# A change to a kernel

A Trainium2 kernel in raw Bass. Each change is traced through the code before it is run; then its result is given, and at the end why.

## The inputs

The reference program's inputs, by name, type and shape:

~~~text
x: float32 [4, 256, 256]
ctx_512: float32 [4, 256, 64]
L0_attn_Wv: float32 [256, 256]
L0_attn_Wg: float32 [256, 256]
L0_attn_bg: float32 [256]
L0_attn_Wq: float32 [256, 256]
L0_attn_bq: float32 [256]
L0_attn_Wo: float32 [256, 256]
L0_xattn_W_k: float32 [64, 64]
L0_xattn_b_k: float32 [64]
L0_xattn_ln_gamma: float32 [256]
L0_xattn_ln_beta: float32 [256]
L0_ffn_router_w: float32 [256, 8]
L0_ffn_gate_w: float32 [8, 256, 256]
L0_ffn_up_w: float32 [8, 256, 256]
L0_ffn_down_w: float32 [8, 256, 256]
L0_ffn_shared_gate_w: float32 [256, 256]
L0_ffn_shared_up_w: float32 [256, 256]
L0_ffn_shared_down_w: float32 [256, 256]
~~~

## The kernel

This version passes the check below. Parts that the changes do not touch are left out, as marked.

~~~python
from contextlib import ExitStack
import concourse.bass as bass
from concourse import mybir
from concourse.alu_op_type import AluOpType as ALU
ACT = mybir.ActivationFunctionType
AX = mybir.AxisListType
F32 = mybir.dt.float32
F32R = mybir.dt.float32r
BF16 = mybir.dt.bfloat16
U32 = mybir.dt.uint32
I32 = mybir.dt.int32
P = 128
LN_EPS = 1e-5
SIM_EPS = 1e-6
DECAY = 0.95
PE_ORDER = """
# ... lines 17 to 40 stand in the diff
    turned1_lo:1 memory:0 centre_kv:0 centre_kv:1 residual2:0 turned1_lo:2 memory:1 sim_stats:0
    turned1_lo:3 residual2:1 sim_scale:0 memory:2 residual3:0 sim_stats:1 residual2:2 sim_scale:1
    memory:3 turned3_lo:0 sim_stats:2 residual3:1 residual2:3 route:0 sim_scale:2 shared_hidden:0
    turned3_lo:1 sim_stats:3 residual3:2 route:1 sim_scale:3 destination:0 destination:1 residual3:3
    turned3_lo:2 shared_hidden:1 route:2 shared_add:0 turned3_lo:3 destination:2 route:3
    destination:3 shared_hidden:2 shared_add:1 slot_table:3 shared_hidden:3 shared_add:2
# ... lines 47 to 59 stand in the diff
        name, _, n = item.partition(":")
        yield name, int(n)
def decoder_kernel(nc, x, ctx_in, Wv, Wg, bg, Wq, bq, Wo, W_k, b_k, gamma, beta,
                   router_w, gate_w, up_w, down_w, sh_gate_w, sh_up_w, sh_down_w, out):
    B, S, D = x.shape
    C = ctx_in.shape[2]
    E = router_w.shape[1]
    KT = D // P
    TB = S // P
    NT = B * TB
    N = B * S
    NS = (N + E * (P - 1)) // P
# ... lines 72 to 80 left out
    TILE_RING = 2 * KT
# ... lines 82 to 86 left out
    with ExitStack() as ctx:
        def sb(name, shape, dt=F32):
            return ctx.enter_context(nc.sbuf_tensor(name, shape, dt))
        def bank(name):
            return ctx.enter_context(nc.psum_tensor(name, [P, 512], F32))
        def sem(name):
            return ctx.enter_context(nc.semaphore(name))
# ... lines 94 to 100 stand in the diff
        xT3_hi = sb("xT3_hi", [P, 2, KT, S], F32R)
        xT3_lo = sb("xT3_lo", [P, 2, KT, S], F32R)
# ... lines 103 to 110 stand in the diff
        dn_hi = sb("dn_hi", [P, E, KT, D], F32R)
        dn_lo = sb("dn_lo", [P, E, KT, D], F32R)
        kvT_all = sb("kvT_all", [C, B, S])
        kv_rows = sb("kv_rows", [P, B, KT, C])
        mixT = sb("mixT", [C, 2, S])
# ... lines 116 to 121 left out
        ez = sb("ez", [P, TB, S])
        hs = xn1
# ... lines 124 to 132 left out
        ident = sb("ident", [P, P])
        below = sb("below", [P, P], BF16)
        ones = sb("ones", [P, P], BF16)
        expo = sb("expo", [P, TB])
# ... lines 137 to 143 stand in the diff
        io_s = sb("io_s", [1, NS])
        bn = sb("bn", [P, 4, B, TB, 6])
        mv = sb("mv", [P, 4, B, TB, 2])
        vareps = sb("vareps", [P, 4, B, TB])
        rstd = sb("rstd", [P, 4, B, TB])
        shift = sb("shift", [P, 4, B, TB])
        eps_row = sb("eps_row", [P, B, TB])
        nmax = sb("nmax", [P, B, TB])
        ssum = sb("ssum", [P, B, TB])
        rsum = sb("rsum", [P, B, TB])
# ... lines 154 to 159 stand in the diff
        dest_f = sb("dest_f", [P, NT])
        dest = sb("dest", [P, NT], U32)
# ... lines 162 to 171 left out
        xg = xs
        xgT_hi, xgT_lo = xT1_hi[:, :, :, 0:P], xT1_lo[:, :, :, 0:P]
        hT_hi, hT_lo = xT1_hi[:, :, :, P:2 * P], xT1_lo[:, :, :, P:2 * P]
        rh = tg
        ry = tq[:, :, :, :].rearrange("p b k s -> p (b k) s")
        bT, bU, bG, bQ, bV, bO, bS, bM = [bank(n) for n in ("bT", "bU", "bG", "bQ", "bV", "bO", "bS", "bM")]
# ... lines 178 to 184 stand in the diff
        ps_kv = bS[:, :].rearrange("p (b k c) -> p b k c", b=B, c=C)
        spare = 2 * TB * E
# ... lines 187 to 191 left out
        psX, psH, psGU, psY = [psT, psS], [psU, psM], [bG, bQ], [psV, psO]
        x_in = [sem(f"x_in{b}") for b in range(B)]
        small_in = {n: sem(f"{n}_in") for n in ("wk", "ctx", "bk", "bias", "wo", "gamma", "beta", "rw", "shd")}
        stage_in = [sem(f"stage_in{r}") for r in range(RING)]
        unit_hi, proj_lo, unit_lo = sem("unit_hi"), sem("proj_lo"), sem("unit_lo")
        ident_raw, ident_made, below_raw, consts_made = sem("ident_raw"), sem("ident_made"), sem("below_raw"), sem("consts_made")
        dve_consts, rows_raw, rows_ready, pad_made = sem("dve_consts"), sem("rows_raw"), sem("rows_ready"), sem("pad_made")
        half_bias, rw_split = sem("half_bias"), sem("rw_split")
        KINDS = LN1, LN2, SIM, LN3 = range(4)
        bn_raw, stats, eps_added, rstd_made, negated, shift_made = ([sem(f"{n}{kind}") for kind in KINDS] for n in
                                                           ("bn_raw", "stats", "eps_added", "rstd_made", "negated", "shift_made"))
# ... lines 203 to 213 stand in the diff
                                               for n in ("ctx_t", "ctxT_made", "kv_done", "kvT_made"))
        kv_rows_done, kv_rows_made = sem("kv_rows_done"), sem("kv_rows_made")
        kv_mean_made, kv_centred, eps_row_made = sem("kv_mean_made"), [sem(f"kv_centred{h}") for h in range(2)], sem("eps_row_made")
# ... lines 217 to 223 stand in the diff
        down_done, y_made = sem("down_done"), sem("y_made")
        added = [sem(f"added{r}") for r in range(TILE_RING)]
# ... lines 226 to 232 stand in the diff
                      (rows(down_w[e]), dn_hi[:, e], dn_lo[:, e])]
        SHARED_LO = 2
# ... lines 235 to 240 left out
        def pad_regions(queue, engine, first, last):
# ... lines 242 to 244 left out
            for e in range(first, last):
                queue.dma_start(x_sorted[bass.ds(count[e - first] + e * REGION, P), :], pad[:, :]).then_inc(padded, 16)
        block = ctx.enter_context(nc.Block())
        @block.sync
        def _(sp):
            def load_x(b):
                sp.dma_start(res[:, b * TB:(b + 1) * TB, :], x[b].rearrange("(t p) d -> p t d", p=P)).then_inc(x_in[b], 16)
# ... lines 252 to 260 left out
            def load(name, dst, src, scattered_words=False):
                sp.dma_start(dst, src, allow_slow_non_contiguous=scattered_words).then_inc(small_in[name], 16)
# ... lines 263 to 278 left out
            sp.wait_ge(pad_made, 1)
            sp.dma_start(x_sorted[E * REGION:E * REGION + P, :], pad[:, :]).then_inc(padded, 16)
            for n in range(PROJ, len(units)):
                load_unit(n)
# ... lines 283 to 289 stand in the diff
            pad_regions(sp, mybir.EngineType.SP, 0, E // 2)
            def first_rows(s, n):
                _, values = nc.values_load_multi_w_load_instructions(
                    tr[0:1, bass.ds(s, n)], engines=[mybir.EngineType.SP], min_val=0, max_val=E * REGION,
                    skip_runtime_bounds_check_because="slot_table's rows start a tile of a region or the padding behind them")
                return values
            def load_rows(r, row):
                sp.dma_start(xg[:, r, :], x_sorted[bass.ds(row, P), :]).then_inc(xg_in[r], 16)
            sp.wait_ge(table_made, 1)
# ... lines 299 to 304 stand in the diff
                store_base(b)
            with sp.Fori(0, NS // TILE_RING - 1) as i:
                row = first_rows(i * TILE_RING + TILE_RING, TILE_RING)
                for q in range(TILE_RING):
                    sp.wait_ge(tx_done, i * TILE_RING + (q + 1))
                    sp.wait_ge(tid_made, i * TILE_RING + (q + 1))
                    load_rows(q, row[q])
            row = first_rows(NS - NS % TILE_RING, NS % TILE_RING)
            for q in range(NS % TILE_RING):
                sp.wait_ge(tx_done, NS - NS % TILE_RING - TILE_RING + q + 1)
                sp.wait_ge(tid_made, NS - NS % TILE_RING - TILE_RING + q + 1)
                load_rows(q, row[q])
        @block.gpsimd
        def _(pool):
            g = nc.gpsimd
            g.memset(ident[:, :], 0.0).then_inc(ident_raw, 1)
            g.memset(expo[:, :], -0.5).then_inc(ident_raw, 1)
# ... lines 322 to 331 left out
            g.iota(xs[:, :, D:D + 1].bitcast(U32), [[P, NT], [1, 1]], 0, 1, True).then_inc(rows_ready, 1)
# ... lines 333 to 335 left out
            def sim_eps(b):
                pool.wait_ge(stats[LN2], b + 1)
                g.tensor_scalar(eps_row[:, b, :], mv[:, LN2, b, :, 1], SIM_EPS / SIM_SCALE ** 2, LN_EPS * SIM_EPS / SIM_SCALE ** 2,
                                ALU.mult, ALU.add).then_inc(eps_row_made, 1)
            def rsqrt(kind, b):
                pool.wait_ge(stats[kind], b + 1)
                if kind == SIM:
                    pool.wait_ge(eps_row_made, b + 1)
                    g.tensor_tensor(vareps[:, kind, b, :], mv[:, kind, b, :, 1], eps_row[:, b, :], ALU.add).then_inc(eps_added[kind], 1)
                else:
                    g.tensor_scalar(vareps[:, kind, b, :], mv[:, kind, b, :, 1], LN_EPS, None, ALU.add).then_inc(eps_added[kind], 1)
                if kind != SIM and (kind, b) != (LN1, 0):
                    g.tensor_scalar(shift[:, kind, b, :], mv[:, kind, b, :, 0], -1.0, None, ALU.mult).then_inc(negated[kind], 1)
                pool.wait_ge(eps_added[kind], b + 1)
                g.tensor_tensor(rstd[:, kind, b, :], vareps[:, kind, b, :], expo[:, :], ALU.pow).then_inc(rstd_made[kind], 1)
                if kind != SIM and (kind, b) != (LN1, 0):
                    pool.wait_ge(negated[kind], b + 1 if kind != LN1 else b)
# ... lines 353 to 372 stand in the diff
            def weight_lo(n):
                pool.wait_ge(unit_hi, n + 1)
                g.tensor_tensor(units[n][2], stage[:, n % RING], f32(units[n][1]), ALU.subtract).then_inc(unit_lo, 1)
# ... lines 376 to 383 stand in the diff
                pool.wait_ge(tid_made, s + 1)
                pool.wait_ge(y_made, s + 1)
                g.indirect_dma_start(out_rows, bass.IndirectOffsetOnAxis(tid[:, s:s + 1], 0), ry[:, s % TILE_RING, :], None,
                                     bounds_check=N - 1, oob_is_err=False, compute_op=ALU.add).then_inc(added[s % TILE_RING], 16)
            pool.wait_ge(base_out, 16 * B)
            for s in range(NS):
                add_rows(s)
            for r in range(TILE_RING):
                pool.wait_ge(added[r], 16 * ((NS - r + TILE_RING - 1) // TILE_RING))
        @block.scalar
        def _(act):
            a = nc.scalar
            def normalise(kind, b, dst, made):
                act.wait_ge(shift_made[kind], b + 1 if kind != LN1 else b)
                for i in range(TB):
                    last = a.activation(dst[:, i, :], res[:, b * TB + i, :], ACT.Identity, bias=shift[:, kind, b, i:i + 1],
                                        scale=rstd[:, kind, b, i:i + 1])
                last.then_inc(sm[made], 1)
            def norm1(b):
                if b == 1:
                    act.wait_ge(sm["xn1_made"], 1)
# ... lines 405 to 415 stand in the diff
            def turned_wk(_):
                act.wait_ge(wk_t, 1)
                a.copy(wkT[:, :], bM[0:C, 0:C]).then_inc(wkT_made, 1)
            def turned_ctx(h):
                act.wait_ge(ctx_t[h], 1)
                if h == 0:
                    act.wait_ge(rows_ready, 1)
                a.copy(xs[0:C, 2 * h:2 * h + 2, 0:S], (psO, psS)[h][0:C]).then_inc(ctxT_made[h], 1)
            def kv_bias(h):
                act.wait_ge(kv_done[h], 1)
                act.wait_ge(small_in["bk"], 16)
                for i in range(2):
                    last = a.activation(kvT(2 * h + i), (psU, psM)[h][0:C, i, :], ACT.Identity, bias=bk[:, :],
                                        accum_out=kv_sum[:, 2 * h + i:2 * h + i + 1])
                last.then_inc(kvT_made[h], 1)
            def turned_kv(_):
                act.wait_ge(kv_rows_done, 1)
                a.copy(kv_rows[:, :, :, :], ps_kv).then_inc(kv_rows_made, 1)
            def mixed(b):
# ... lines 435 to 438 left out
            def turned1_hi(b):
# ... lines 440 to 449 left out
            def gate_tanh(b):
# ... lines 451 to 455 left out
                last.then_inc(sm["tg_made"], 1)
            def query_tanh(b):
# ... lines 458 to 462 left out
                last.then_inc(sm["tq_made"], 1)
            def turned2(b):
# ... lines 465 to 467 left out
                a.copy(xT2[:, b % 2], psU).then_inc(sm["xT2_made"], 1)
            def softmax_exp(b):
                act.wait_ge(sm["z_made"], b + 1)
                if b >= 1:
                    act.wait_ge(sm["x3_made"], b * TB)
                for i in range(TB):
                    last = a.activation(ez[:, i, :], z[:, i, :], ACT.Exp, bias=nmax[:, b, i:i + 1],
                                        scale=-1.0, accum_out=ssum[:, b, i:i + 1])
                last.then_inc(sm["exp_made"], 1)
# ... lines 477 to 504 stand in the diff
                    halve_biases()
                    halved = True
                if (name, n) == ("shared_tanh", B - 1):
# ... lines 508 to 511 left out
            def rows_hi(s, r, reused):
# ... lines 513 to 515 left out
                a.copy(xgT_hi[:, r], psX[r][:, :, 0:P]).then_inc(xg_hi_made, 1)
            def tile_tanh(s, r, reused):
# ... lines 518 to 524 stand in the diff
                    act.wait_ge(down_done, s - 1)
                a.copy(hT_hi[:, r], psH[r][:, :, 0:P]).then_inc(hT_hi_made, 1)
            def result(s, r, q, n):
# ... lines 528 to 534 stand in the diff
            rows_hi(2, 0, True)
            for s in range(NS + 1):
                if s + 1 < NS:
                    tile_tanh(s + 1, (s + 1) % 2, s + 1 >= 2)
                if s == NS - 1:
# ... lines 540 to 547 left out
        def _(dve):
# ... lines 549 to 554 left out
            v.memset(pad[:, D:D + 1].bitcast(U32), NOWHERE).then_inc(pad_made, 1)
            def statistics(kind, b, tile, updated=None):
                for i in range(TB):
                    if updated:
                        dve.wait_ge(sm[updated], b * TB + i + 1)
                    v.bn_stats(bn[:, kind, b, i, :], tile(i)).then_inc(bn_raw[kind], 1)
                for i in range(TB):
                    dve.wait_ge(bn_raw[kind], b * TB + i + 1)
                    last = v.bn_aggr(mv[:, kind, b, i, :], bn[:, kind, b, i, :])
                last.then_inc(stats[kind], 1)
# ... lines 565 to 567 left out
            def norm1(b):
# ... lines 569 to 573 left out
            def weight_lo(n):
# ... lines 575 to 581 left out
                v.tensor_tensor(xT3_lo[:, b % 2], psM, f32(xT3_hi[:, b % 2]), ALU.subtract).then_inc(sm["xT3_lo_made"], 1)
# ... lines 583 to 600 left out
                    v.scalar_tensor_tensor(res[:, t, :], psO[:, i, :], MEM_SCALE, res[:, t, :], ALU.mult, ALU.add).then_inc(sm["x2_made"], 1)
# ... lines 602 to 612 left out
            def sim_scale(b):
# ... lines 614 to 616 left out
                dve.wait_ge(rstd_made[SIM], b + 1)
# ... lines 618 to 622 left out
                if b >= 1:
                    dve.wait_ge(sm["exp_made"], b)
                for i in range(TB):
                    last = v.tensor_tensor_reduce(z[:, i, :], psS[:, i, :], bet[:, :], -1.0, LARGE, ALU.add, ALU.min,
                                                  nmax[:, b, i:i + 1])
                last.then_inc(sm["z_made"], 1)
            def residual3(b):
# ... lines 630 to 640 stand in the diff
                v.tensor_reduce(mx[:, b, :], ps_lg, AX.X, ALU.max).then_inc(sm["mx_made"], 1)
                dve.wait_ge(sm["mx_made"], n)
# ... lines 643 to 645 left out
                last.then_inc(sm["cand_made"], 1)
                dve.wait_ge(sm["cand_made"], n)
                v.tensor_reduce(idx[:, :], ps_lg, AX.X, ALU.min).then_inc(sm["idx_made"], 1)
                dve.wait_ge(sm["idx_made"], n)
                v.tensor_tensor(onehot[:, b * TB:(b + 1) * TB, :], ps_lg, idx[:, :].unsqueeze(2).to_broadcast([P, TB, E]),
                                ALU.is_equal).then_inc(sm["onehot_made"], 1)
            def destination(b):
                n = b + 1
                tiles = slice(b * TB, (b + 1) * TB)
# ... lines 655 to 657 left out
                v.tensor_tensor(ps_rank, ps_rank, io_reg[:, :, :], ALU.add).then_inc(sm["row_made"], 1)
                dve.wait_ge(sm["row_made"], n)
                v.tensor_tensor(row_e[:, :, :], ps_rank, onehot[:, tiles, :], ALU.mult).then_inc(sm["row_picked"], 1)
                dve.wait_ge(sm["row_picked"], n)
                v.tensor_reduce(dest_f[:, tiles], row_e[:, :, :], AX.X, ALU.add).then_inc(sm["dest_summed"], 1)
                dve.wait_ge(sm["dest_summed"], n)
                v.tensor_copy(dest[:, tiles], dest_f[:, tiles]).then_inc(sm["dest_made"], 1)
            def slot_table(_):
                step = [0]
                dve.wait_ge(sm["rank_done"], B)
# ... lines 668 to 678 left out
                link(v.tensor_tensor(cmp_s[:, :, :], cmp_s[:, :, :], ntile.unsqueeze(1).to_broadcast([1, NS, E]), ALU.mult))
                link(v.tensor_reduce(preceding[:, :], cmp_s[:, :, :], AX.X, ALU.add))
                link(v.tensor_tensor(offset, tile_s, preceding[:, :], ALU.subtract))
                link(v.tensor_scalar(tr_f[:, :], offset, float(P), None, ALU.mult))
# ... lines 683 to 698 stand in the diff
                dve.wait_ge(rw_split, 1)
                v.tensor_tensor(rw_lo[:, :, :], rw[:, :, :], f32(rw_hi[:, :, :]), ALU.subtract).then_inc(rw_split, 1)
            steps = {"stats1": stats1, "norm1": norm1, "weight_lo": weight_lo, "turned1_lo": turned1_lo,
# ... lines 702 to 705 left out
            for name, n in steps_of(DVE_ORDER):
                steps[name](n)
                if (name, n) == ("memory", 0):
                    split_router()
            def hidden(s, r):
# ... lines 711 to 720 stand in the diff
                v.tensor_tensor(hT_lo[:, r], psH[r][:, :, 0:P], f32(hT_hi[:, r]), ALU.subtract).then_inc(hT_lo_made, 1)
            rows_lo(0, 0, 0)
# ... lines 723 to 744 left out
        def _(pe):
            T = nc.tensor
            def product(out_ap, pairs):
                terms = [(a, c) for a, _, c, _ in pairs] + [(b, c) for _, b, c, _ in pairs] + [(a, d) for a, _, _, d in pairs]
                for i, (l, r) in enumerate(terms):
                    last = T.matmul(out_ap, l, r, start=(i == 0), stop=(i == len(terms) - 1))
                return last
            def turn(ps, rows_of, done):
                for i in range(TB):
                    for k in range(KT):
                        last = T.transpose(ps[:, k, i * P:(i + 1) * P], rows_of[:, i, k * P:(k + 1) * P], ident[:, :])
                last.then_inc(sm[done], 1)
# ... lines 757 to 763 left out
            def turn2(b):
                pe.wait_ge(sm["x2_made"], (b + 1) * TB)
                if b == 0:
                    pe.wait_ge(kvT_made[0], 1)
                else:
# ... lines 769 to 780 stand in the diff
                pe.wait_ge(sm["xT1_lo_made"], b + 1)
                if b >= 1:
                    pe.wait_ge(sm[read], b)
# ... lines 784 to 786 left out
                last.then_inc(sm[done], 1)
            def turn_wk(_):
                pe.wait_ge(small_in["wk"], 16)
                pe.wait_ge(ident_made, 1)
                T.transpose(bM[0:C, 0:C], wk_nat[:, :], ident[0:C, 0:C]).then_inc(wk_t, 1)
# ... lines 792 to 811 left out
            def recall(b):
# ... lines 813 to 823 left out
            def context_mix(b):
# ... lines 825 to 829 left out
            def similarity(b):
# ... lines 831 to 833 left out
                else:
                    pe.wait_ge(sm["z_made"], b)
                for i in range(TB):
                    last = T.matmul(psS[:, i, :], mixT[:, b % 2, i * P:(i + 1) * P], kvT(b), start=True, stop=True)
                last.then_inc(sm["sim_done"], 1)
            def router(b):
# ... lines 840 to 851 stand in the diff
                pe.wait_ge(dve_consts, 2)
                pe.wait_ge(sm["onehot_made"], b + 1)
                if b == 0:
                    pe.wait_ge(sm["xT1_lo_made"], B)
# ... lines 856 to 861 left out
                for i in range(1, TB):
                    for t in range(first, first + i):
                        last = T.matmul(ps_rank[:, i, :], ones[:, :], onehot[:, t, :], start=False, stop=True)
                if b == B - 1:
# ... lines 866 to 888 stand in the diff
                                        start=(k == 0), stop=(k == KT - 1))
                last.then_inc(sm["sd_done"], 1)
            steps = {"turn1": turn1, "turn2": turn2, "turn3": turn3, "turn_wk": turn_wk, "turn_ctx": turn_ctx,
                     "kv": kv, "turn_kv": turn_kv, "context_mix": context_mix, "recall": recall, "similarity": similarity,
# ... lines 893 to 901 stand in the diff
            def rows_turn(s, r, q, loads, reused):
                pe.wait_ge(xg_in[q], loads * 16)
# ... lines 904 to 913 left out
            def gate_up(s, r, e, reused):
                pe.wait_ge(xg_lo_made, s + 1)
                if reused:
                    pe.wait_ge(rh_made, s - 1)
                product(psGU[r][:, :], [(xgT_hi[:, r, k, :], xgT_lo[:, r, k, :], gu_hi[:, e, k, :], gu_lo[:, e, k, :])
                                        for k in range(KT)]).then_inc(gu_done, 1)
            def hidden_turn(s, r, reused):
                pe.wait_ge(rh_made, s + 1)
# ... lines 922 to 926 left out
            def down(s, r, e, reused):
                pe.wait_ge(hT_lo_made, s + 1)
                if reused:
                    pe.wait_ge(y_made, s - 1)
                product(psY[r][:, 0, :], [(hT_hi[:, r, k, :], hT_lo[:, r, k, :], dn_hi[:, e, k, :], dn_lo[:, e, k, :])
                                          for k in range(KT)]).then_inc(down_done, 1)
            pe.wait_ge(table_made, 1)
            e = experts(0, NS)
# ... lines 935 to 945 stand in the diff
                if s < NS:
                    hidden_turn(s, s % 2, s >= 2)
                if s >= 1 and s != NS - 1:
# ... lines 949 to 973 left out
~~~

## The check

Each version is built for the chip and then run in the instruction-level simulator with its race detector on. The run must end, and the outputs must be finite and agree with the reference within bounds. A version can fail by a data race, a semaphore race, a deadlock, NaN or inf, wrong values, a read of memory that it has not written, or a refusal by the build. The simulator fills memory that was never written with NaN and refuses most reads of bytes that still belong to an earlier tile. The race detector takes semaphore waits and drains, with what follows from them, as order. Queue order serves between TensorE's matmuls and transposes, except in the row-tile case below; on another engine it does not order a compute instruction's write after an earlier compute instruction's read, whatever the distance. It also counts as data races, when nothing orders them, two engines on one PSUM bank and 32-partition quadrant, reads included; two matmuls from different row tiles of one tiling mode into one bank and quadrant; and two Pool instructions in which different Q7 cores both read or both write the same 16 partitions, the cores being counted from each operand's start partition. A wait on an engine's compute instruction covers its earlier compute instructions. Most reads of SBUF or PSUM bytes last written under another tensor's name are refused, padding included.

## Change 1, to the kernel above

~~~diff
--- before.py
+++ after.py
@@ -17,24 +17,24 @@
     turn1:0 turn_wk:0 turn_ctx:0 turn_ctx:1 gate:0 query:0 value:0 turn1:1 kv:0 kv:1 query:1 gate:1
     recall:0 turn1:2 turn_kv:0 turn2:0 value:1 context_mix:0 gate:2 similarity:0 turn1:3 recall:1
     query:2 turn2:1 value:2 context_mix:1 gate:3 similarity:1 recall:2 query:3 turn2:2 value:3
-    context_mix:2 turn3:0 similarity:2 recall:3 router:0 shared_up:0 turn2:3 router_turn:0
-    shared_gate:0 context_mix:3 turn3:1 similarity:3 router:1 rank:0 shared_gate:1 router_turn:1
-    shared_down:0 rank:1 shared_up:1 turn3:2 router:2 router_turn:2 shared_gate:2 turn3:3 rank:2
-    shared_up:2 router:3 router_turn:3 rank:3 shared_down:1 shared_gate:3 shared_up:3 shared_down:2
-    shared_down:3
+    context_mix:2 turn3:0 similarity:2 recall:3 router:0 turn2:3 shared_gu:0 context_mix:3 turn3:1
+    similarity:3 router:1 rank:0 shared_turn:0 shared_down:0 rank:1 shared_gu:1 turn3:2 router:2
+    turn3:3 rank:2 shared_gu:2 router:3 rank:3 shared_turn:1 shared_down:1 shared_gu:3 shared_turn:2
+    shared_down:2 shared_turn:3 shared_down:3
 """.split()
 ACT_ORDER = """
     weight_hi:0 weight_hi:1 turned1_hi:0 weight_hi:2 turned_ctx:0 gate_tanh:0 turned_ctx:1 norm1:1
     query_tanh:0 turned_wk:0 turned1_hi:1 weight_hi:3 norm1:2 weight_hi:4 kv_bias:0 kv_bias:1
     weight_hi:5 weight_hi:6 weight_hi:7 gate_tanh:1 turned1_hi:2 turned2:0 turned_kv:0 query_tanh:1
-    weight_hi:8 mixed:0 weight_hi:9 norm1:3 weight_hi:10 gate_tanh:2 turned1_hi:3 weight_hi:11
-    weight_hi:12 weight_hi:13 turned2:1 weight_hi:14 query_tanh:2 softmax_exp:0 mixed:1 weight_hi:15
-    weight_hi:16 weight_hi:17 weight_hi:18 gate_tanh:3 query_tanh:3 turned2:2 norm3:0 weight_hi:19
-    mixed:2 turned3_hi:0 softmax_exp:1 weight_hi:20 router_copy:0 weight_hi:21 turned2:3
-    score_tanh:0 norm3:1 shared_tanh:0 mixed:3 weight_hi:22 turned3_hi:1 softmax_exp:2 router_copy:1
-    score_tanh:1 norm3:2 softmax_exp:3 turned3_hi:2 shared_tanh:1 weight_hi:23 router_copy:2
-    weight_hi:24 norm3:3 turned3_hi:3 weight_hi:25 weight_hi:26 router_copy:3 score_tanh:2
-    weight_hi:27 weight_hi:28 shared_tanh:2 score_tanh:3 shared_tanh:3
+    weight_hi:8 mixed:0 centred:0 weight_hi:9 norm1:3 weight_hi:10 gate_tanh:2 turned1_hi:3
+    weight_hi:11 weight_hi:12 weight_hi:13 turned2:1 weight_hi:14 query_tanh:2 softmax_exp:0 mixed:1
+    centred:1 weight_hi:15 weight_hi:16 weight_hi:17 weight_hi:18 gate_tanh:3 query_tanh:3 turned2:2
+    squares:0 weight_hi:19 mixed:2 centred:2 turned3_hi:0 softmax_exp:1 weight_hi:20 weight_hi:21
+    turned2:3 score_tanh:0 squares:1 shared_tanh:0 mixed:3 centred:3 weight_hi:22 turned3_hi:1
+    softmax_exp:2 score_tanh:1 shared_turned:0 squares:2 softmax_exp:3 turned3_hi:2 shared_tanh:1
+    weight_hi:23 weight_hi:24 squares:3 turned3_hi:3 weight_hi:25 weight_hi:26 score_tanh:2
+    weight_hi:27 weight_hi:28 shared_tanh:2 score_tanh:3 shared_turned:1 shared_tanh:3
+    shared_turned:2 shared_turned:3
 """.split()
 DVE_ORDER = """
     stats1:0 norm1:0 weight_lo:0 weight_lo:1 turned1_lo:0 weight_lo:2 stats1:1 stats1:2 stats1:3
@@ -47,13 +47,13 @@
     shared_add:3
 """.split()
 POOL_ORDER = """
-    rstd1:0 rstd1:1 rstd1:2 rstd1:3 weight_lo:3 weight_lo:4 weight_lo:5 weight_lo:6 sim_eps:0
-    weight_lo:7 weight_lo:8 weight_lo:9 weight_lo:10 sim_rstd:0 weight_lo:11 weight_lo:12 sim_eps:1
-    weight_lo:13 weight_lo:14 weight_lo:15 weight_lo:16 sim_rstd:1 rstd3:0 weight_lo:17 weight_lo:18
-    weight_lo:19 sim_eps:2 sim_rstd:2 rstd3:1 weight_lo:20 scale_rows:0 weight_lo:21 weight_lo:22
-    sim_eps:3 sim_rstd:3 rstd3:2 scale_rows:1 scatter:0 rstd3:3 weight_lo:23 weight_lo:24 scatter:1
-    scale_rows:2 scatter:2 scale_rows:3 scatter:3 weight_lo:25 weight_lo:26 weight_lo:27
-    weight_lo:28
+    rstd1:0 rstd1:1 rstd1:2 rstd1:3 weight_lo:3 weight_lo:4 weight_lo:5 weight_lo:6 centre:0
+    sim_eps:0 weight_lo:7 weight_lo:8 weight_lo:9 weight_lo:10 sim_rstd:0 weight_lo:11 weight_lo:12
+    centre:1 sim_eps:1 weight_lo:13 weight_lo:14 weight_lo:15 weight_lo:16 sim_rstd:1 rstd3:0
+    weight_lo:17 weight_lo:18 weight_lo:19 centre:2 sim_eps:2 sim_rstd:2 rstd3:1 weight_lo:20
+    row_meta:0 weight_lo:21 weight_lo:22 centre:3 sim_eps:3 sim_rstd:3 rstd3:2 row_meta:1 scatter:0
+    rstd3:3 weight_lo:23 weight_lo:24 scatter:1 row_meta:2 scatter:2 row_meta:3 scatter:3
+    weight_lo:25 weight_lo:26 weight_lo:27 weight_lo:28
 """.split()
 def steps_of(order):
     for item in order:
@@ -94,7 +94,7 @@
         res = sb("res", [P, NT, D])
         xs = sb("xs", [P, NT, W])
         xn1 = sb("xn1", [P, 2, TB, D])
-        xn3 = sb("xn3", [P, 2, TB, D])
+        hrow = sb("hrow", [P, 2, TB, D])
         xT1_hi = sb("xT1_hi", [P, 2, KT, S], F32R)
         xT1_lo = sb("xT1_lo", [P, 2, KT, S], F32R)
         xT2 = sb("xT2", [P, 2, KT, S])
@@ -103,8 +103,8 @@
         gqv_hi = sb("gqv_hi", [P, PROJ, KT, D], F32R)
         gqv_lo = sb("gqv_lo", [P, PROJ, KT, D], F32R)
         wo = sb("wo", [P, KT, D])
-        shw_hi = sb("shw_hi", [P, 2, KT, D], F32R)
-        shw_lo = sb("shw_lo", [P, 2, KT, D], F32R)
+        shw_hi = sb("shw_hi", [P, KT, 2 * D], F32R)
+        shw_lo = sb("shw_lo", [P, KT, 2 * D], F32R)
         shd = sb("shd", [P, KT, D])
         gu_hi = sb("gu_hi", [P, E, KT, 2 * D], F32R)
         gu_lo = sb("gu_lo", [P, E, KT, 2 * D], F32R)
@@ -137,7 +137,6 @@
         rw = sb("rw", [P, KT, E])
         rw_hi = sb("rw_hi", [P, KT, E], F32R)
         rw_lo = sb("rw_lo", [P, KT, E], F32R)
-        lgT = sb("lgT", [E, S])
         io_e8 = sb("io_e8", [P, TB, E])
         io_reg = sb("io_reg", [P, TB, E])
         io_k = sb("io_k", [P, E, NT])
@@ -154,6 +153,11 @@
         mx = sb("mx", [P, B, TB])
         sct = sb("sct", [P, B, TB])
         score = sb("score", [P, B, TB])
+        ssq = sb("ssq", [P, B, TB])
+        half_r2 = sb("half_r2", [P, B, TB])
+        minus_m = sb("minus_m", [P, B, TB])
+        meta = sb("meta", [P, NS, 3])
+        unused = sb("unused", [P, D])
         idx = sb("idx", [P, TB])
         onehot = sb("onehot", [P, NT, E], BF16)
         row_e = sb("row_e", [P, TB, E])
@@ -178,7 +182,6 @@
         def halves(b):
             return b[:, :].rearrange("p (k n) -> p k n", k=2)
         psT, psU, psG, psQ, psV, psO, psS, psM = [halves(b) for b in (bT, bU, bG, bQ, bV, bO, bS, bM)]
-        ps_lgT = bM[0:E, 0:S]
         ps_lg = bM[:, S:S + TB * E].rearrange("p (t e) -> p t e", e=E)
         ps_rank = bT[:, 0:TB * E].rearrange("p (t e) -> p t e", e=E)
         ps_count = bT[:, TB * E:TB * E + E]
@@ -203,11 +206,11 @@
         names = ("xn1_made", "t1_done", "xT1_hi_made", "xT1_lo_made", "g_done", "q_done", "v_done",
                  "tg_made", "tq_made", "stored", "scanned", "loaded", "o_done",
                  "x2_made", "t2_done", "xT2_made", "mix_done", "mixT_made", "sim_done", "scaled",
-                 "z_made", "exp_made", "rsum_made", "x3_made", "xn3_made",
-                 "t3_done", "xT3_hi_made", "xT3_lo_made", "lgT_done", "lgT_copied", "lg_done", "lg_copied",
-                 "mx_made", "sct_made", "score_made", "xs_made", "cand_made", "idx_made", "onehot_made",
+                 "z_made", "exp_made", "rsum_made", "centred", "x3_made", "squared",
+                 "t3_done", "xT3_hi_made", "xT3_lo_made", "lg_done",
+                 "minus_made", "mean_made", "mx_made", "sct_made", "score_made", "scale_made", "meta_made", "half_r2_made", "cand_made", "idx_made", "onehot_made",
                  "rank_done", "row_made", "row_picked", "dest_summed", "dest_made",
-                 "shg_done", "shu_done", "th_made", "ht_made", "h_made", "sd_done", "base_made")
+                 "shared_done", "th_made", "ht_made", "h_made", "hs_done", "hs_made", "sd_done", "base_made")
         sm = {n: sem(n) for n in names}
         wk_t, wkT_made = sem("wk_t"), sem("wkT_made")
         ctx_t, ctxT_made, kv_done, kvT_made = ([sem(f"{n}{h}") for h in range(2)]
@@ -217,7 +220,7 @@
         table_step, counts_made, table_made = sem("table_step"), sem("counts_made"), sem("table_made")
         base_out, padded, scattered = sem("base_out"), sem("padded"), sem("scattered")
         xg_in = [sem(f"xg_in{r}") for r in range(TILE_RING)]
-        tid_made = sem("tid_made")
+        tid_made, meta_copied = sem("tid_made"), sem("meta_copied")
         tx_done, xg_hi_made, xg_lo_made = sem("tx_done"), sem("xg_hi_made"), sem("xg_lo_made")
         gu_done, rth_made, rt_made, rh_made = sem("gu_done"), sem("rth_made"), sem("rt_made"), sem("rh_made")
         th_done, hT_hi_made, hT_lo_made = sem("th_done"), sem("hT_hi_made"), sem("hT_lo_made")
@@ -226,7 +229,7 @@
         def rows(w):
             return w.rearrange("(k p) n -> p k n", p=P)
         units = [(rows(w), gqv_hi[:, i], gqv_lo[:, i]) for i, w in enumerate((Wg, Wq, Wv))]
-        units += [(rows(w), shw_hi[:, i], shw_lo[:, i]) for i, w in enumerate((sh_gate_w, sh_up_w))]
+        units += [(rows(w), shw_hi[:, :, i * D:(i + 1) * D], shw_lo[:, :, i * D:(i + 1) * D]) for i, w in enumerate((sh_gate_w, sh_up_w))]
         for e in range(E):
             units += [(rows(gate_w[e]), gu_hi[:, e, :, 0:D], gu_lo[:, e, :, 0:D]),
                       (rows(up_w[e]), gu_hi[:, e, :, D:2 * D], gu_lo[:, e, :, D:2 * D]),
@@ -283,7 +286,7 @@
                 if n == RING:
                     load("shd", shd[:, :, :], rows(sh_down_w))
             def store_base(b):
-                sp.wait_ge(sm["base_made"], b + 1)
+                sp.wait_ge(sm["base_made"], (b + 1) * TB)
                 sp.dma_start(out_rows[b * S:(b + 1) * S, :].rearrange("(t p) d -> p t d", p=P),
                              res[:, b * TB:(b + 1) * TB, :]).then_inc(base_out, 16)
             sp.wait_ge(counts_made, 1)
@@ -299,6 +302,7 @@
             row = first_rows(0, TILE_RING)
             sp.wait_ge(padded, 16 * (E + 1))
             sp.wait_ge(scattered, 16 * NT)
+            sp.wait_ge(sm["base_made"], TILE_RING)
             for q in range(TILE_RING):
                 load_rows(q, row[q])
             for b in range(B):
@@ -353,20 +357,35 @@
                     pool.wait_ge(rstd_made[kind], b + 1)
                     g.tensor_tensor(shift[:, kind, b, :], shift[:, kind, b, :], rstd[:, kind, b, :],
                                     ALU.mult).then_inc(shift_made[kind], 1)
-            def scale_rows(b):
+            def centre(b):
+                pool.wait_ge(stats[LN2], b + 1)
+                if b == 0:
+                    pool.wait_ge(rows_ready, 1)
+                g.tensor_scalar(minus_m[:, b, :], mv[:, LN2, b, :, 0], -1.0, -1.0 / S, ALU.mult, ALU.add).then_inc(sm["minus_made"], 1)
+                for i in range(TB):
+                    last = g.tensor_scalar(xs[:, b * TB + i, D + 3:D + 4], mv[:, LN2, b, i, 0:1], 1.0 / S, None, ALU.add)
+                last.then_inc(sm["mean_made"], 1)
+            def rstd3(b):
+                pool.wait_ge(sm["squared"], (b + 1) * TB)
+                g.tensor_scalar(vareps[:, LN3, b, :], ssq[:, b, :], 4.0 / D, 4.0 * LN_EPS, ALU.mult, ALU.add).then_inc(eps_added[LN3], 1)
+                pool.wait_ge(eps_added[LN3], b + 1)
+                g.tensor_tensor(rstd[:, LN3, b, :], vareps[:, LN3, b, :], expo[:, :], ALU.pow).then_inc(rstd_made[LN3], 1)
+                pool.wait_ge(rstd_made[LN3], b + 1)
+                g.tensor_tensor(half_r2[:, b, :], rstd[:, LN3, b, :], rstd[:, LN3, b, :], ALU.mult).then_inc(sm["half_r2_made"], 1)
+            def row_meta(b):
+                tiles = slice(b * TB, (b + 1) * TB)
                 pool.wait_ge(sm["sct_made"], b + 1)
+                pool.wait_ge(rstd_made[LN3], b + 1)
                 g.tensor_scalar(score[:, b, :], sct[:, b, :], 0.5, 0.5, ALU.mult, ALU.add).then_inc(sm["score_made"], 1)
                 pool.wait_ge(sm["score_made"], b + 1)
-                if b == 0:
-                    pool.wait_ge(kv_done[0], 1)
-                    pool.wait_ge(kv_done[1], 1)
-                for i in range(TB):
-                    last = g.tensor_scalar(xs[:, b * TB + i, 0:D], xn3[:, b % 2, i, :], score[:, b, i:i + 1], 1.0, ALU.mult, ALU.mult)
-                last.then_inc(sm["xs_made"], 1)
+                pool.wait_ge(rows_ready, 1)
+                g.tensor_tensor(xs[:, tiles, D + 1], score[:, b, :], rstd[:, LN3, b, :], ALU.mult).then_inc(sm["scale_made"], 1)
+                pool.wait_ge(sm["scale_made"], b + 1)
+                g.tensor_tensor(xs[:, tiles, D + 2], xs[:, tiles, D + 1], xs[:, tiles, D + 1], ALU.mult).then_inc(sm["meta_made"], 1)
             def scatter(b):
                 pool.wait_ge(sm["dest_made"], b + 1)
-                pool.wait_ge(sm["xs_made"], b + 1)
-                pool.wait_ge(rows_ready, 1)
+                pool.wait_ge(sm["meta_made"], b + 1)
+                pool.wait_ge(sm["mean_made"], b + 1)
                 for t in range(b * TB, (b + 1) * TB):
                     g.indirect_dma_start(x_sorted, bass.IndirectOffsetOnAxis(dest[:, t:t + 1], 0), xs[:, t, :], None,
                                          bounds_check=E * REGION - 1, oob_is_err=False).then_inc(scattered, 16)
@@ -376,8 +395,8 @@
             steps = {"rstd1": lambda b: rsqrt(LN1, b),
                      "sim_eps": sim_eps,
                      "sim_rstd": lambda b: rsqrt(SIM, b),
-                     "rstd3": lambda b: rsqrt(LN3, b),
-                     "scale_rows": scale_rows, "scatter": scatter, "weight_lo": weight_lo}
+                     "centre": centre, "rstd3": rstd3,
+                     "row_meta": row_meta, "scatter": scatter, "weight_lo": weight_lo}
             for name, n in steps_of(POOL_ORDER):
                 steps[name](n)
             def add_rows(s):
@@ -405,11 +424,21 @@
                 if b >= 2:
                     act.wait_ge(sm["t1_done"], b - 1)
                 normalise(LN1, b, xn1[:, b % 2], "xn1_made")
-            def norm3(b):
-                if b >= 2:
-                    act.wait_ge(sm["t3_done"], b - 1)
-                    act.wait_ge(sm["xs_made"], b - 1)
-                normalise(LN3, b, xn3[:, b % 2], "xn3_made")
+            def centred(b):
+                act.wait_ge(sm["minus_made"], b + 1)
+                act.wait_ge(sm["x2_made"], (b + 1) * TB)
+                if b == 0:
+                    act.wait_ge(kv_done[0], 1)
+                    act.wait_ge(kv_done[1], 1)
+                for i in range(TB):
+                    last = a.activation(xs[:, b * TB + i, 0:D], res[:, b * TB + i, :], ACT.Identity, bias=minus_m[:, b, i:i + 1])
+                last.then_inc(sm["centred"], 1)
+            def squares(b):
+                act.wait_ge(sm["x3_made"], (b + 1) * TB)
+                for i in range(TB):
+                    if b * TB + i >= 1:
+                        act.wait_ge(sm["squared"], b * TB + i)
+                    a.activation(unused[:, :], xs[:, b * TB + i, 0:D], ACT.Square, accum_out=ssq[:, b, i:i + 1]).then_inc(sm["squared"], 1)
             def weight_hi(n):
                 act.wait_ge(stage_in[n % RING], 16 * (n // RING + 1))
                 a.copy(units[n][1], stage[:, n % RING]).then_inc(unit_hi, 1)
@@ -477,28 +506,33 @@
             def turned3_hi(b):
                 act.wait_ge(sm["t3_done"], b + 1)
                 if b >= 2:
-                    act.wait_ge(sm["lgT_done"], b - 1)
-                    act.wait_ge(sm["shg_done"], b - 1)
-                    act.wait_ge(sm["shu_done"], b - 1)
+                    act.wait_ge(sm["lg_done"], b - 1)
+                    act.wait_ge(sm["shared_done"], (b - 1) * TB)
                 a.copy(xT3_hi[:, b % 2], psM).then_inc(sm["xT3_hi_made"], 1)
-            def router_copy(b):
-                act.wait_ge(sm["lgT_done"], b + 1)
-                if b >= 1:
-                    act.wait_ge(sm["lg_done"], b)
-                a.copy(lgT[:, :], ps_lgT).then_inc(sm["lgT_copied"], 1)
             def score_tanh(b):
                 act.wait_ge(sm["mx_made"], b + 1)
-                a.activation(sct[:, b, :], mx[:, b, :], ACT.Tanh, scale=0.5).then_inc(sm["sct_made"], 1)
+                act.wait_ge(rstd_made[LN3], b + 1)
+                for i in range(TB):
+                    last = a.activation(sct[:, b, i:i + 1], mx[:, b, i:i + 1], ACT.Tanh, scale=rstd[:, LN3, b, i:i + 1])
+                last.then_inc(sm["sct_made"], 1)
             def shared_tanh(b):
-                act.wait_ge(sm["shg_done"], b + 1)
+                act.wait_ge(rstd_made[LN3], b + 1)
+                if b >= 2:
+                    act.wait_ge(sm["hs_done"], b - 1)
+                for i in range(TB):
+                    act.wait_ge(sm["shared_done"], b * TB + i + 1)
+                    a.activation(hrow[:, b % 2, i, :], psGU[i][:, 0:D], ACT.Tanh,
+                                 scale=rstd[:, LN3, b, i:i + 1]).then_inc(sm["th_made"], 1)
+            def shared_turned(b):
+                act.wait_ge(sm["hs_done"], b + 1)
                 if b >= 2:
                     act.wait_ge(sm["sd_done"], b - 1)
-                a.activation(hs[:, b % 2], psG, ACT.Tanh, scale=0.5).then_inc(sm["th_made"], 1)
-            steps = {"norm1": norm1, "norm3": norm3, "weight_hi": weight_hi, "turned_wk": turned_wk, "turned_ctx": turned_ctx, "kv_bias": kv_bias,
+                a.copy(hs[:, b % 2], psO).then_inc(sm["hs_made"], 1)
+            steps = {"norm1": norm1, "centred": centred, "squares": squares, "weight_hi": weight_hi, "turned_wk": turned_wk, "turned_ctx": turned_ctx, "kv_bias": kv_bias,
                      "turned_kv": turned_kv, "mixed": mixed, "turned1_hi": turned1_hi, "gate_tanh": gate_tanh,
                      "query_tanh": query_tanh, "turned2": turned2, "softmax_exp": softmax_exp,
-                     "turned3_hi": turned3_hi, "router_copy": router_copy, "score_tanh": score_tanh,
-                     "shared_tanh": shared_tanh}
+                     "turned3_hi": turned3_hi, "score_tanh": score_tanh,
+                     "shared_tanh": shared_tanh, "shared_turned": shared_turned}
             halved = False
             for name, n in steps_of(ACT_ORDER):
                 if name in ("gate_tanh", "query_tanh") and not halved:
@@ -518,7 +552,8 @@
                 act.wait_ge(gu_done, s + 1)
                 if reused:
                     act.wait_ge(th_done, s - 1)
-                a.activation(rh[:, r, :], psGU[r][:, 0:D], ACT.Tanh, scale=0.5).then_inc(rth_made, 1)
+                act.wait_ge(meta_copied, s + 1)
+                a.activation(rh[:, r, :], psGU[r][:, 0:D], ACT.Tanh, scale=meta[:, s, 0:1]).then_inc(rth_made, 1)
             def hidden_hi(s, r, reused):
                 act.wait_ge(th_done, s + 1)
                 if reused:
@@ -528,7 +563,7 @@
                 act.wait_ge(down_done, s + 1)
                 if n is not None:
                     act.wait_ge(added[q], n * 16)
-                a.mul(ry[:, q, :], psY[r][:, 0, :], 0.5).then_inc(y_made, 1)
+                a.activation(ry[:, q, :], psY[r][:, 0, :], ACT.Identity, bias=meta[:, s, 2:3], scale=meta[:, s, 1:2]).then_inc(y_made, 1)
             rows_hi(0, 0, False)
             rows_hi(1, 1, False)
             tile_tanh(0, 0, False)
@@ -630,11 +665,11 @@
                 dve.wait_ge(sm["exp_made"], b + 1)
                 v.reciprocal(rsum[:, b, :], ssum[:, b, :]).then_inc(sm["rsum_made"], 1)
                 dve.wait_ge(sm["rsum_made"], b + 1)
+                dve.wait_ge(sm["centred"], b + 1)
                 for i in range(TB):
                     t = b * TB + i
-                    v.scalar_tensor_tensor(res[:, t, :], ez[:, i, :], rsum[:, b, i:i + 1], res[:, t, :],
+                    v.scalar_tensor_tensor(xs[:, t, 0:D], ez[:, i, :], rsum[:, b, i:i + 1], xs[:, t, 0:D],
                                            ALU.mult, ALU.add).then_inc(sm["x3_made"], 1)
-                statistics(LN3, b, lambda i: res[:, b * TB + i, :], "x3_made")
             def route(b):
                 n = b + 1
                 dve.wait_ge(sm["lg_done"], n)
@@ -683,16 +718,20 @@
                 v.tensor_scalar(te[:, :], te_f, E - 1.0, None, ALU.min)
                 v.scalar_tensor_tensor(tr[:, :], te_f, float(REGION), tr_f[:, :], ALU.mult, ALU.add).then_inc(table_made, 1)
             def shared_hidden(b):
-                h = hs[:, b % 2]
-                dve.wait_ge(sm["th_made"], b + 1)
-                v.scalar_tensor_tensor(h, h, 1.0, psG, ALU.add, ALU.mult).then_inc(sm["ht_made"], 1)
-                dve.wait_ge(sm["ht_made"], b + 1)
-                dve.wait_ge(sm["shu_done"], b + 1)
-                v.tensor_tensor(h, h, psQ, ALU.mult).then_inc(sm["h_made"], 1)
+                for i in range(TB):
+                    n = b * TB + i + 1
+                    h = hrow[:, b % 2, i, :]
+                    dve.wait_ge(sm["th_made"], n)
+                    v.scalar_tensor_tensor(h, h, 1.0, psGU[i][:, 0:D], ALU.add, ALU.mult).then_inc(sm["ht_made"], 1)
+                    dve.wait_ge(sm["ht_made"], n)
+                    v.scalar_tensor_tensor(h, h, 2.0, psGU[i][:, D:2 * D], ALU.mult, ALU.mult).then_inc(sm["h_made"], 1)
             def shared_add(b):
-                rows_b = res[:, b * TB:(b + 1) * TB, :]
                 dve.wait_ge(sm["sd_done"], b + 1)
-                v.scalar_tensor_tensor(rows_b, psV, 0.5, rows_b, ALU.mult, ALU.add).then_inc(sm["base_made"], 1)
+                dve.wait_ge(sm["half_r2_made"], b + 1)
+                for i in range(TB):
+                    t = b * TB + i
+                    v.scalar_tensor_tensor(res[:, t, :], psV[:, i, :], half_r2[:, b, i:i + 1], xs[:, t, 0:D],
+                                           ALU.mult, ALU.add).then_inc(sm["base_made"], 1)
             def split_router():
                 dve.wait_ge(small_in["rw"], 16)
                 v.tensor_copy(rw_hi[:, :, :], rw[:, :, :]).then_inc(rw_split, 1)
@@ -711,10 +750,11 @@
                 dve.wait_ge(rth_made, s + 1)
                 v.scalar_tensor_tensor(rh[:, r, :], rh[:, r, :], 1.0, psGU[r][:, 0:D], ALU.add, ALU.mult).then_inc(rt_made, 1)
                 dve.wait_ge(rt_made, s + 1)
-                v.tensor_tensor(rh[:, r, :], rh[:, r, :], psGU[r][:, D:2 * D], ALU.mult).then_inc(rh_made, 1)
+                v.scalar_tensor_tensor(rh[:, r, :], rh[:, r, :], 2.0, psGU[r][:, D:2 * D], ALU.mult, ALU.mult).then_inc(rh_made, 1)
             def rows_lo(s, r, q):
                 dve.wait_ge(xg_hi_made, s + 1)
                 v.tensor_tensor(xgT_lo[:, r], psX[r][:, :, 0:P], f32(xgT_hi[:, r]), ALU.subtract).then_inc(xg_lo_made, 1)
+                v.tensor_copy(meta[:, bass.ds(s, 1), :], xg[:, q:q + 1, D + 1:D + 4]).then_inc(meta_copied, 1)
                 v.tensor_copy(tid[:, bass.ds(s, 1)], xg[:, q, D:D + 1].bitcast(U32)).then_inc(tid_made, 1)
             def hidden_lo(s, r):
                 dve.wait_ge(hT_hi_made, s + 1)
@@ -769,12 +809,12 @@
                     pe.wait_ge(sm["mixT_made"], b)
                 turn(psU, res[:, b * TB:(b + 1) * TB, :], "t2_done")
             def turn3(b):
-                pe.wait_ge(sm["xn3_made"], b + 1)
+                pe.wait_ge(sm["x3_made"], (b + 1) * TB)
                 if b == 0:
                     pe.wait_ge(kvT_made[1], 1)
                 else:
                     pe.wait_ge(sm["onehot_made"], b)
-                turn(psM, xn3[:, b % 2], "t3_done")
+                turn(psM, xs[:, b * TB:(b + 1) * TB, 0:D], "t3_done")
             def project(b, w, ps, done, read):
                 pe.wait_ge(proj_lo, w + 1)
                 pe.wait_ge(sm["xT1_hi_made"], b + 1)
@@ -840,12 +880,9 @@
                 pe.wait_ge(rw_split, 2)
                 pe.wait_ge(sm["xT3_hi_made"], b + 1)
                 pe.wait_ge(sm["xT3_lo_made"], b + 1)
-                product(ps_lgT, [(rw_hi[:, k, :], rw_lo[:, k, :], xT3_hi[:, b % 2, k, :], xT3_lo[:, b % 2, k, :])
-                                 for k in range(KT)]).then_inc(sm["lgT_done"], 1)
-            def router_turn(b):
-                pe.wait_ge(sm["lgT_copied"], b + 1)
-                for i in range(TB):
-                    last = T.transpose(ps_lg[:, i, :], lgT[:, i * P:(i + 1) * P], ident[0:E, 0:E])
+                for i in range(TB):
+                    last = product(ps_lg[:, i, :], [(xT3_hi[:, b % 2, k, i * P:(i + 1) * P], xT3_lo[:, b % 2, k, i * P:(i + 1) * P],
+                                                     rw_hi[:, k, :], rw_lo[:, k, :]) for k in range(KT)])
                 last.then_inc(sm["lg_done"], 1)
             def rank(b):
                 pe.wait_ge(consts_made, 1)
@@ -866,23 +903,34 @@
                     for t in range(NT):
                         last = T.matmul(ps_count, ones[:, :], onehot[:, t, :], start=(t == 0), stop=(t == NT - 1))
                 last.then_inc(sm["rank_done"], 1)
-            def shared(b, w, ps, done, read):
-                pe.wait_ge(unit_lo, w + 1)
+            def shared_gu(b):
+                pe.wait_ge(unit_lo, SHARED_LO)
                 pe.wait_ge(sm["xT3_hi_made"], b + 1)
                 pe.wait_ge(sm["xT3_lo_made"], b + 1)
-                pe.wait_ge(sm[read], B)
-                if b >= 1:
-                    pe.wait_ge(sm["h_made"], b)
-                for m in range(KT):
-                    last = product(ps[:, m, :], [(shw_hi[:, w, k, m * P:(m + 1) * P], shw_lo[:, w, k, m * P:(m + 1) * P],
-                                                  xT3_hi[:, b % 2, k, :], xT3_lo[:, b % 2, k, :]) for k in range(KT)])
-                last.then_inc(sm[done], 1)
+                if b == 0:
+                    pe.wait_ge(sm["tg_made"], B)
+                    pe.wait_ge(sm["tq_made"], B)
+                for i in range(TB):
+                    if b >= 1:
+                        pe.wait_ge(sm["h_made"], (b - 1) * TB + i + 1)
+                    product(psGU[i][:, :], [(xT3_hi[:, b % 2, k, i * P:(i + 1) * P], xT3_lo[:, b % 2, k, i * P:(i + 1) * P],
+                                             shw_hi[:, k, :], shw_lo[:, k, :]) for k in range(KT)]).then_inc(sm["shared_done"], 1)
+            def shared_turn(b):
+                pe.wait_ge(sm["h_made"], (b + 1) * TB)
+                if b == 0:
+                    pe.wait_ge(sm["x2_made"], B * TB)
+                else:
+                    pe.wait_ge(sm["hs_made"], b)
+                for i in range(TB):
+                    for k in range(KT):
+                        last = T.transpose(psO[:, k, i * P:(i + 1) * P], hrow[:, b % 2, i, k * P:(k + 1) * P], ident[:, :])
+                last.then_inc(sm["hs_done"], 1)
             def shared_down(b):
                 pe.wait_ge(small_in["shd"], 16)
-                pe.wait_ge(sm["h_made"], b + 1)
+                pe.wait_ge(sm["hs_made"], b + 1)
                 pe.wait_ge(sm["loaded"], B)
                 if b >= 1:
-                    pe.wait_ge(sm["base_made"], b)
+                    pe.wait_ge(sm["base_made"], b * TB)
                 for i in range(TB):
                     for k in range(KT):
                         last = T.matmul(psV[:, i, :], hs[:, b % 2, k, i * P:(i + 1) * P], shd[:, k, :],
@@ -893,9 +941,8 @@
                      "gate": lambda b: project(b, 0, psG, "g_done", "tg_made"),
                      "query": lambda b: project(b, 1, psQ, "q_done", "tq_made"),
                      "value": lambda b: project(b, 2, psV, "v_done", "loaded"),
-                     "router": router, "router_turn": router_turn, "rank": rank,
-                     "shared_gate": lambda b: shared(b, 0, psG, "shg_done", "tg_made"),
-                     "shared_up": lambda b: shared(b, 1, psQ, "shu_done", "tq_made"),
+                     "router": router, "rank": rank,
+                     "shared_gu": shared_gu, "shared_turn": shared_turn,
                      "shared_down": shared_down}
             for name, n in steps_of(PE_ORDER):
                 steps[name](n)
@@ -935,11 +982,11 @@
             pe.wait_ge(unit_lo, len(units) - PROJ)
             rows_turn(0, 0, 0, 1, False)
             rows_turn(1, 1, 1, 1, False)
-            pe.wait_ge(sm["h_made"], B)
+            pe.wait_ge(sm["h_made"], B * TB)
             gate_up(0, 0, e[0], False)
             rows_turn(2, 0, 2, 1, True)
             gate_up(1, 1, e[1], False)
-            pe.wait_ge(sm["base_made"], B)
+            pe.wait_ge(sm["base_made"], B * TB)
             for s in range(NS + 1):
                 if s == NS - 1:
                     down(s - 1, (s - 1) % 2, e[s - 1], True)
~~~

### Trace

1. Hunks in order.
- Order lists: PE gains shared_gu and shared_turn and loses shared_gate, shared_up and router_turn. ACT gains centred, squares and shared_turned and loses norm3 and router_copy. Pool gains centre and row_meta and loses scale_rows.
- Buffers: xn3 becomes hrow, shw_* becomes [P, KT, 2D], lgT goes, and ssq, half_r2, minus_m, meta and unused come in.
- PSUM: ps_lgT goes. The router writes ps_lg in bM directly, shared_gu writes whole banks bG and bQ, and shared_turn writes psO.
- Semaphores: centred, squared, minus_made, mean_made, scale_made, meta_made, half_r2_made, shared_done, hs_done, hs_made and meta_copied are new. base_made, h_made and th_made now count tiles.
- SP: store_base counts tiles, and the first load_rows wait for base_made.
- Pool: centre, rstd3 and row_meta. ACT: centred, squares, per-tile tanh, and meta as scale and bias.
- DVE: residual3 writes xs, shared_hidden and shared_add go per tile, and rows_lo copies meta.
- PE: turn3 reads xs, the router puts tokens on partitions, and shared_gu, shared_turn and the final waits change.

2. Algebra. `4.0 / D, 4.0 * LN_EPS` with power -0.5 gives r = rstd/2.
- Score: tanh(r·mx) is tanh(logit/2), as a sigmoid needs.
- Shared: h = 2(1+t)·g·u on raw products. The true value is 0.5(1+t)·4r²·g·u = h·r², and `half_r2` is r·r.
- Expert: m = score·r. The tanh scale is meta[0] = m, and the output scale is meta[1] = m².
- Mean: centring takes off mean + 1/S, since a softmax row sums to 1 and D equals S. meta[2] adds it back once per token through `bias=meta[:, s, 2:3]`.
The values agree.

3. xs reuse. Could centred(0) overwrite the turned context that kv still reads? It waits for kv_done[0] and kv_done[1]. Could load_rows overwrite xs tiles 0 to 3 while shared_add reads them? `sp.wait_ge(sm["base_made"], TILE_RING)` waits for 4 tile increments, and these come from DVE in tile order. The reads by squares precede rstd3, then half_r2_made, then shared_add. The reads by turn3 precede sd_done on PE. These are ordered.

4. Columns D+1 to D+3 of xs and pad depend on W and on memsets in left-out lines, so nothing rests on them here.

5. PSUM. router(b) writes ps_lg at bM columns 256 onward, over psM's second half, after xT3_lo_made. turn3(b+1) waits for onehot_made b, which follows DVE's reads. The two groups in the bank open one after the other, so a start flag never clears an open group; this is the zero-region rule of the Trainium skill's PSUM page. shared_gu(b) for tile i waits for h_made (b-1)·2+i+1, which follows both the tanh and DVE reads of that bank. No conflict appears.

6. New operands. shared_hidden's second op reads h from SBUF and psGU from PSUM, so only one tensor input is in PSUM. Pool touches only SBUF in centre, rstd3 and row_meta. The [P, 1] scales and biases are fp32 in SBUF. All are legal.

7. Can the new steps on ACT and Pool wait on each other? The first link is batch 0. ACT `centred:0` needs minus_made 1, from Pool centre:0. Pool needs weight_lo:3 to weight_lo:6 before it, so unit_hi 7. ACT has issued weight_hi:0 to weight_hi:8 before centred:0, giving 9. This one proceeds.

8. Batch 1. centred:1 needs minus_made 2, so Pool must pass weight_lo:7 to weight_lo:12 and sim_rstd:0. unit_hi must reach 13, and ACT has issued through weight_hi:14, giving 15. sim_rstd:0 needs DVE's sim_stats:0, on which softmax_exp:0, earlier on ACT, already depends. It proceeds.

9. Batch 2. centred:2 needs minus_made 3, so Pool must pass weight_lo:19 (unit_hi 20) and rstd3:0 (squared 2). ACT has `squares:0 weight_hi:19 mixed:2 centred:2`, giving unit_hi 20 and squared 2. It proceeds with no margin, so batch 3 deserves exact counting.

10. Batch 3. The ACT list is `weight_hi:20 weight_hi:21 turned2:3 score_tanh:0 squares:1 shared_tanh:0 mixed:3 centred:3 weight_hi:22`. weight_hi:0 to weight_hi:21 are issued before centred:3, so unit_hi can be at most 22. The Pool list is `row_meta:0 weight_lo:21 weight_lo:22 centre:3`. weight_lo(22) begins with `pool.wait_ge(unit_hi, n + 1)`, a wait for 23. centred(3) begins with `act.wait_ge(sm["minus_made"], b + 1)`, a wait for 4, and the fourth increment comes only from centre(3).

11. Is there another way out? The printed source of unit_hi is `a.copy(units[n][1], ...).then_inc(unit_hi, 1)` in weight_hi, all of it on ACT. DVE's weight_lo body is left out, but it handles units 0 to 2 and is the consumer side. minus_made is incremented once per centre call. Each engine executes its own stream, and a later instruction cannot pass a blocked wait; the Trainium skill's PSUM page gives ScalarE and GpSimdE queues as strict FIFO. The cycle is:
- ACT centred:3 waits for Pool centre:3.
- Pool centre:3 stands behind weight_lo:22.
- weight_lo:22 waits for ACT weight_hi:22.
- weight_hi:22 stands behind centred:3.

12. Was this cycle in the old order? There, Pool's weight_lo:22 preceded sim_eps:3, and ACT had `mixed:3 weight_hi:22` with no wait on Pool's batch-3 work between them. The new centred:3 closes the loop.

13. Does anything fail before it? The steps up to there showed ordered accesses. Afterwards DVE's residual3:3 waits for centred 4 and stops, and so do squares:3, rstd3:3 and every tile step. The remaining new pieces check out briefly: the meta copy precedes the tid copy on DVE, so SP's tid_made wait covers its read of xg, and hrow reuse waits for hs_done b-1.

14. Weighing. The cycle at batch 3 depends on no timing and is met on every schedule. Uncertainty remains only in left-out lines such as W, the pad memset and any unseen unit_hi increment. The forecast is a deadlock between ACT at centred:3 and Pool at weight_lo:22.

Verdict before the run: it deadlocks (chance of passing: 3 in 100).

### Result

The version deadlocked.

~~~text
DeadlockException: Deadlock detected!
simulate(): machine quiescent with 16 timeline(s) still parked — deadlock:
  core 0 I-1355: parked on SemWait { wait: SyncWait { sync_type: semaphore, id: 181, ant_name: Some("xT3_hi_made"), wait_mode: sem_ge_imm, wait_value: Some(2), wait_reg: None }, receive_overhead_ns: 7 }
  core 0 I-139: parked on SemWait { wait: SyncWait { sync_type: semaphore, id: 117, ant_name: Some("unit_hi"), wait_mode: sem_ge_imm, wait_value: Some(23), wait_reg: None }, receive_overhead_ns: 0 }
  core 0 I-2064: parked on SemWait { wait: SyncWait { sync_type: semaphore, id: 181, ant_name: Some("xT3_hi_made"), wait_mode: sem_ge_imm, wait_value: Some(2), wait_reg: None }, receive_overhead_ns: 12 }
  core 0 I-449: parked on SemWait { wait: SyncWait { sync_type: semaphore, id: 117, ant_name: Some("unit_hi"), wait_mode: sem_ge_imm, wait_value: Some(23), wait_reg: None }, receive_overhead_ns: 35 }
[cut]
~~~

## Trying a fix

Step 10 found this: the message's `unit_hi` waits for 23 are for `weight_hi:22`, queued behind `centred:3`. The `xT3_hi_made` waits for 2 need `turned3_hi:1`, farther back. The message is cut. Putting `weight_hi:22` first gives Pool its count without moving any Pool work.

~~~diff
--- before.py
+++ after.py
@@ -31,5 +31,5 @@
     centred:1 weight_hi:15 weight_hi:16 weight_hi:17 weight_hi:18 gate_tanh:3 query_tanh:3 turned2:2
     squares:0 weight_hi:19 mixed:2 centred:2 turned3_hi:0 softmax_exp:1 weight_hi:20 weight_hi:21
-    turned2:3 score_tanh:0 squares:1 shared_tanh:0 mixed:3 centred:3 weight_hi:22 turned3_hi:1
+    turned2:3 score_tanh:0 squares:1 shared_tanh:0 mixed:3 weight_hi:22 centred:3 turned3_hi:1
     softmax_exp:2 score_tanh:1 shared_turned:0 squares:2 softmax_exp:3 turned3_hi:2 shared_tanh:1
     weight_hi:23 weight_hi:24 squares:3 turned3_hi:3 weight_hi:25 weight_hi:26 score_tanh:2
~~~

`weight_hi:22` now issues before `centred:3`, so `unit_hi` reaches 23, `weight_lo:22` runs, and `centre:3` raises `minus_made` to 4. The later lists, followed through `shared_turned:3` and `shared_add:3`, show no further cycle in the printed waits. `squares:3` stands behind `weight_hi:24`, which likely needs only an earlier stage slot freed. Left-out waits after `shared_tanh:3`, initialisation of the metadata columns and numerical bounds remain the risks, and they look small. Chance of passing: 84 in 100.

The patched version passed the check.

The run confirms the swap in `ACT_ORDER` (the patched version was not run on a chip). It cures the fault: the circular wait is gone, and every wait and all of change 1's work stay. It gives up issuing `centred:3` directly after `mixed:3`; it now stands behind `weight_hi:22` and that copy's `stage_in` wait. Putting `centre:3` just before `weight_lo:22` in `POOL_ORDER` is another place, not run here. The forecast's stage slot was a guess at left-out lines.

## Why change 1 failed

The deciding rule is that each stream runs in its written order, and a blocked wait holds what follows. Before the change, no ACT step ahead of `weight_hi:22` needed a Pool step behind `weight_lo:22`, so this pair closed no loop. The Trainium skill's hang page names unsatisfiable semaphore waits as a usual cause of hangs, so the unpatched order would hang a chip too (not run).

The trace in hindsight. The forecast was right, by the true cause. Step 10 decided it, and step 11 closed the loop.

Step 13 is false in "DVE's residual3:3 waits for centred 4 and stops". DVE never gets there: `turned3_lo:1` stands earlier and reads the `xT3_hi` that `turned3_hi:1`, behind `centred:3`, would write. Step 5 is false in "turn3(b+1) waits for onehot_made b": `pe.wait_ge(sm["onehot_made"], b)` is in `turn3(b)`, so the count for b+1 is b+1; the order still holds.

Step 14's doubt about an unseen `unit_hi` increment is settled by the parked wait for 23. The doubt about W and the pad columns in step 4 is settled for the checker by the patched version, which passed.

To carry over. When a hand-ordered step on one engine gains a wait on a step of another engine, count for each batch the increments issued before the wait and those the other engine needs before it signals. The last batch can fail by one where an earlier batch just fits.
